# A change to a kernel

A Trainium2 kernel in raw Bass. Each change is traced through the code before it is run; then its result is given, and at the end why.

## The inputs

From the reference program:

~~~python
kernel_name = 'mk_early_fusion_d2_tok_img512_r4_1bf166'
~~~

The reference program's inputs, by name, type and shape:

~~~text
x: float32 [32, 3, 96, 96]
txt: float32 [32, 77, 128]
L0_tok_W_main: float32 [64, 768]
L0_tok_b_main: float32 [64]
L0_tok_W_sx: float32 [16, 768]
L0_tok_b_sx: float32 [16]
L0_tok_W_sy: float32 [16, 768]
L0_tok_b_sy: float32 [16]
L0_tok_ln_g: float32 [128]
L0_tok_ln_b: float32 [128]
L0_attn_qkv1_w: float32 [128, 384]
L0_attn_qkv2_w: float32 [128, 384]
L0_attn_proj_w: float32 [128, 128]
L0_attn_conv1_w: float32 [16, 6]
L0_attn_conv1_b: float32 [16]
L0_attn_conv2_w: float32 [4, 16]
L0_attn_conv2_b: float32 [4]
L0_attn_chain_logit: float32 []
L0_ffn_Wg: float32 [128, 8]
L0_ffn_W1: float32 [8, 128, 256]
L0_ffn_b1: float32 [8, 256]
L0_ffn_W2: float32 [8, 256, 128]
L0_ffn_b2: float32 [8, 128]
L1_attn_Wq: float32 [128, 128]
L1_attn_bq: float32 [128]
L1_attn_Wk: float32 [128, 128]
L1_attn_bk: float32 [128]
L1_attn_Wv: float32 [128, 128]
L1_attn_bv: float32 [128]
L1_attn_Wo: float32 [128, 128]
L1_attn_bo: float32 [128]
L1_attn_rel_k: float32 [137, 16]
L1_attn_rel_v: float32 [137, 16]
L1_ffn_router_w: float32 [128, 8]
L1_ffn_router_b: float32 [8]
L1_ffn_Wi: float32 [8, 128, 512]
L1_ffn_Wh: float32 [8, 128, 512]
L1_ffn_b: float32 [8, 512]
L1_ffn_Wo: float32 [8, 128, 128]
L1_ffn_bo: float32 [8, 128]
~~~

## The kernel

This version passes the check below. Parts that the changes do not touch are left out, as marked.

~~~python
from contextlib import ExitStack, contextmanager
import numpy as np
import concourse.bass as bass
from concourse import mybir
F32 = mybir.dt.float32
F16 = mybir.dt.float16
ALU = mybir.AluOpType
ACT = mybir.ActivationFunctionType
AX_X = mybir.AxisListType.X
B = 32
NT = 36
TX = 77
N = NT + TX
D = 128
# ... lines 15 to 18 left out
HB = 4
class Steps:
    def __init__(self, engine, sem, loop=0, per=0):
        self.engine, self.sem, self.base, self.per, self.n = engine, sem, loop * per, per, 0
# ... lines 23 to 49 left out
def after(engine, sem, count):
    if count > 0:
        engine.wait_ge(sem, count)
def ln_tiles(ph, tag, parts):
    return {n: ph.sb(f"{tag}_{n}", [parts, B, 6] if n == "stats" else [parts, B])
            for n in ("stats", "sum", "diff", "var", "std", "rstd", "offset")}
def ln_variance(dve, steps, t, images, var_ready):
    st = t["stats"][:, images]
    dve.tensor_tensor(t["sum"][:, images], st[:, :, 1], st[:, :, 4], ALU.add).then_inc(steps.sem, 1)
    dve.tensor_tensor(t["diff"][:, images], st[:, :, 1], st[:, :, 4], ALU.subtract).then_inc(steps.sem, 1)
    steps.n += 2
    steps.done(dve.tensor_tensor(t["var"][:, images], st[:, :, 2], st[:, :, 5], ALU.add))
    steps.done(dve.scalar_tensor_tensor(t["diff"][:, images], t["diff"][:, images], D / 4.0, t["diff"][:, images], ALU.mult, ALU.mult))
    dve.tensor_tensor(t["var"][:, images], t["diff"][:, images], t["var"][:, images], ALU.add).then_inc(var_ready, 1)
def ln_scale(dve, steps, t, images, scale_ready):
    steps.done(dve.reciprocal(t["rstd"][:, images], t["std"][:, images]))
    dve.scalar_tensor_tensor(t["offset"][:, images], t["sum"][:, images], -0.5, t["rstd"][:, images], ALU.mult, ALU.mult)\
# ... lines 67 to 73 stand in the diff
        if hn is None:
            hn = ph.sb("hn", [N, B, D])
        t = ln_tiles(ph, "ln", N)
        names = "stats_done var_ready std_ready scale_ready dve_step by_act by_dve turned moved gated".split()
        s = {n: ph.sem(n) for n in names}
        def images(g):
            return slice(M * g, M * g + M)
        with ph.block() as block:
            @block.vector
            def _(dve):
                steps = Steps(dve, s["dve_step"])
                def statistics(g, which):
# ... lines 86 to 103 stand in the diff
            def _(pe):
                def gate_products(k):
                    if k == 0:
                        pe.wait_ge(gate_in, gate_count)
                    pe.wait_ge(s["moved"], k + 1)
                    for i in range(4):
# ... lines 110 to 122 stand in the diff
                            if gate is not None and b // 4 >= 2:
                                gate_products(b // 4 - 2)
                if gate is not None:
                    gate_products(2 * G - 2)
                    gate_products(2 * G - 1)
                    pe.wait_ge(s["gated"], 2 * G)
# ... lines 129 to 150 stand in the diff
    with Phase(nc, "front") as ph:
        sb = ph.sb
        xv, xh = sb("xv", [128, 3, B * 6, CW]), sb("xh", [128, 3, B, CW, 6])
        w_main, w_x, w_y = sb("w_main", [128, 2, 3, 64]), sb("w_x", [128, PARTS, 3, 32]), sb("w_y", [128, PARTS, 3, 32])
        bias, gain, shift = sb("bias", [D, 1]), sb("gain", [NT, D]), sb("shift", [NT, D])
        tokT, tok = sb("tokT", [D, 2, COLS]), sb("tok", [NT, 2, M, D])
        hn = sb("hn", [N, 2, M, D])
        tok_ln, row_ln = ln_tiles(ph, "tok", NT), ln_tiles(ph, "row", N)
        names = ("weights_in small_in tokens_made tokT_ready tok_turned tok_stats tok_var tok_std tok_scale tok_normed gained h_ready "
                 "row_stats row_var row_std row_scale row_normed row_turned hT_ready tok_step row_step").split()
# ... lines 161 to 163 left out
        def images(g):
            return slice(M * g, M * g + M)
        with ph.block() as block:
            @block.sync
            def _(sp):
                sp.dma_start(w_x[:], dram["tok_w_x"]).then_inc(s["weights_in"], 16)
                for g in range(G):
                    rows = slice(6 * M * g, 6 * M * (g + 1))
# ... lines 172 to 175 left out
                    sp.dma_start(xh[:, :, images(g)], dram["x_h"][:, :, images(g)]).then_inc(x_in[g], 16)
                    if g == 0:
                        sp.dma_start(bias[:], dram["tok_bias"]).then_inc(s["small_in"], 16)
                        sp.dma_start(gain[:], dram["tok_gain"].partition_broadcast(NT)).then_inc(s["small_in"], 16)
                        sp.dma_start(shift[:], dram["tok_shift"].partition_broadcast(NT)).then_inc(s["small_in"], 16)
                    sp.dma_start(h[NT:N, images(g), :], dram["txt"][images(g)].rearrange("b t d -> t b d")).then_inc(txt_in[g], 16)
# ... lines 182 to 185 left out
            def _(pe):
                def embed(g, steps):
                    for i in steps:
                        p, c = (1, 2, 0, 3)[i // 3], i % 3
                        rows = slice(6 * M * g, 6 * M * (g + 1))
                        x_v = xv[:, c, rows, p:p + 11:2]
                        x_h = xh[:, c, images(g), p:p + 11:2, :]
                        first, last = i == 0, i == 11
                        if i < 6:
                            for j in range(2):
                                pe.matmul(ps[32 * j:32 * j + 32, g % 2, 0:COLS], w_main[:, p - 1, c, 32 * j:32 * j + 32], x_v,
                                          start=first, stop=i == 5)
                        pe.matmul(ps[64:96, g % 2, 0:COLS], w_x[:, p, c, :], x_v, start=first, stop=last)
                        mm = pe.matmul(ps[96:128, g % 2, 0:COLS], w_y[:, p, c, :], x_h, start=first, stop=last)
                    if last:
                        mm.then_inc(s["tokens_made"], 1)
                def turn_tokens(g):
                    pe.wait_ge(s["tokT_ready"], g + 1)
                    after(pe, s["tok_normed"], M * (g - 1))
                    for i in range(M):
                        tr = pe.transpose(ps[0:NT, 2 + 2 * (g % 2) + i // 4, i % 4 * D:(i % 4 + 1) * D],
                                          tokT[:, g % 2, i * NT:(i + 1) * NT], ident[:])
                    tr.then_inc(s["tok_turned"], 1)
                def turn_rows(g):
                    for half in range(2):
                        after(pe, s["hT_ready"], 2 * (g - 1) + half + 1)
                        for i in range(4 * half, 4 * half + 4):
                            pe.wait_ge(s["row_normed"], M * g + i + 1)
                            tr = pe.transpose(ps[:, 6 + half, i % 4 * N:(i % 4 + 1) * N], hn[:, g % 2, i, :], ident[0:N, 0:N])
                        tr.then_inc(s["row_turned"], 1)
# ... lines 216 to 228 left out
            def _(act):
                def move_tokens(g):
                    act.wait_ge(s["tokens_made"], g + 1)
                    after(act, s["tok_turned"], g - 1)
                    act.activation(tokT[:, g % 2], ps[:, g % 2, 0:COLS], ACT.Identity, bias=bias[:]).then_inc(s["tokT_ready"], 1)
                def root(g, t, parts, var, std):
                    act.wait_ge(s[var], g + 1)
                    act.activation(t["std"][:, images(g)], t["var"][:, images(g)], ACT.Sqrt, bias=eps[0:parts], scale=1.0 / D)\
                       .then_inc(s[std], 1)
                def norm_tokens(g):
                    act.wait_ge(s["tok_scale"], g + 1)
                    after(act, s["h_ready"], g - 1)
                    for i in range(M):
                        b = M * g + i
                        act.activation(tok[:, g % 2, i, :], ps[0:NT, 2 + 2 * (g % 2) + i // 4, i % 4 * D:(i % 4 + 1) * D], ACT.Identity,
                                       bias=tok_ln["offset"][:, b:b + 1], scale=tok_ln["rstd"][:, b:b + 1]).then_inc(s["tok_normed"], 1)
                def norm_rows(g):
                    act.wait_ge(s["row_scale"], g + 1)
                    after(act, s["row_turned"], 2 * (g - 1))
                    for i in range(M):
                        b = M * g + i
                        act.activation(hn[:, g % 2, i, :], h[:, b, :], ACT.Identity, bias=row_ln["offset"][:, b:b + 1],
                                       scale=row_ln["rstd"][:, b:b + 1]).then_inc(s["row_normed"], 1)
                def move_rows(g):
                    for half in range(2):
                        act.wait_ge(s["row_turned"], 2 * g + half + 1)
                        b = M * g + 4 * half
                        act.activation(hT[:, b:b + 4, :], ps[:, 6 + half, 0:4 * N].rearrange("p (b n) -> p b n", n=N),
                                       ACT.Copy).then_inc(s["hT_ready"], 1)
# ... lines 258 to 276 left out
            def _(dve):
                tok_steps, row_steps = Steps(dve, s["tok_step"]), Steps(dve, s["row_step"])
                def tok_stats(g):
# ... lines 280 to 283 left out
                    dve.wait_ge(s["tok_stats"], M * (g + 1))
                def row_stats(g, which):
                    for i in which:
                        dve.bn_stats(row_ln["stats"][:, M * g + i, :], h[:, M * g + i, :]).then_inc(s["row_stats"], 1)
                def gains(g):
                    dve.wait_ge(s["tok_normed"], M * (g + 1))
                    x = tok[:, g % 2]
                    dve.tensor_tensor(x, x, gain[:].unsqueeze(1).broadcast_to([NT, M, D]), ALU.mult).then_inc(s["gained"], 1)
# ... lines 292 to 296 left out
                for g in range(G + 1):
# ... lines 298 to 307 left out
                    if g:
                        row_stats(g - 1, range(3, M))
                        dve.wait_ge(s["row_stats"], M * g)
# ... lines 311 to 313 left out
                    if g:
                        dve.wait_ge(s["row_std"], g)
# ... lines 316 to 318 left out
def logic_attention(nc, h, hT, ps, ident, eps, dram, room):
    W = H * N
    R, G, C = 16, 7, 6
    RING, SAVED = 8, 5
    UNITS, STEPS, PAIRS = 15, 8, 4
    HALF = HB * N
    PV, FIRST = N + DK, 6
    CA, CB, GA, X, Y = 0, 2, 4, 6, 7
    SCORED = {0: ((0, 0), (0, 1)), 1: ((1, 0), (1, 1)), 2: ((2, 0),), 3: ((2, 1),), 4: ((3, 0),), 5: ((3, 1),)}
    maps = nc.dram_tensor("la_maps", (SAVED, N, C, W), F32, kind="Internal").ap()
    with Phase(nc, "la") as ph:
# ... lines 330 to 348 left out
        rows, ln = room[:, 0:B * D].rearrange("p (b d) -> p b d", b=B), ln_tiles(ph, "ln", N)
        S, ST = sb("S", [N, 4, 2, W]), sb("ST", [N, 2, W])
# ... lines 351 to 353 left out
        gate = sb("gate", [N, 4, W])
# ... lines 355 to 378 left out
        def banks(bank, parts=N):
# ... lines 380 to 393 left out
        with ph.block() as block:
# ... lines 395 to 458 left out
            def _(pool):
                def shift(z, i):
# ... lines 461 to 463 left out
                    pool.tensor_tensor(P[:, z % 2, i, :, 0:N], by_head(S[:, z % 4, i]), per_head(top[:, i]),
                                       ALU.subtract).then_inc(s["shifted"], 1)
# ... lines 466 to 484 left out
            def _(pe):
# ... lines 486 to 543 left out
                def turn_softmax(f, i):
# ... lines 545 to 548 left out
                    for hd in range(H):
                        tr = pe.transpose(ps[0:N, (CB, CA)[i] + hd // HB, col(hd % HB)], P[:, f % 2, i, hd, 0:N], ident[0:N, 0:N])
                    tr.then_inc(s["PT_made"], 1)
                def values(f):
                    pe.wait_ge(s["S_out"], 2 * min(f + 2, B))
                    pe.matmul(ps[0:N, X, 0:2 * D], hT[:, f, :], w_v[:], start=True, stop=True).then_inc(s["V_made"], 1)
# ... lines 555 to 570 left out
                def turn_mix(e):
# ... lines 572 to 575 left out
                    for hd in range(H):
                        tr = pe.transpose(ps[0:N, GA + hd // HB, col(hd % HB)], mix[:, e % 2, col(hd)], ident[0:N, 0:N])
                    tr.then_inc(s["ET_made"], 1)
# ... lines 579 to 589 left out
                def base(e):
                    pe.wait_ge(s["ET_ready"], e + 1)
                    after(pe, s["added"], e)
                    after(pe, s["S_out"], 2 * min(e + 6, B))
                    attend(Y, V1[:, e % 5], ET[:]).then_inc(s["base_made"], 1)
                def project(b):
# ... lines 596 to 599 left out
                    for side, w in enumerate((w_n, w_m)):
                        for t in range(2):
                            mm = pe.matmul(ps[:, GA, col(2 * side + t)], w[:, t, :], hT[:, b, :], start=True, stop=True)
# ... lines 603 to 606 left out
                def turn_rows(k):
                    pe.wait_ge(s["rows_ready"], TURNS.index(k) + 1)
                    if k == 0:
                        pe.wait_ge(s["hid_ready"], UNITS * B)
                    elif k == 4:
                        pe.wait_ge(s["ET_ready"], B)
                    elif k == 6:
                        pe.wait_ge(s["ych_ready"], B)
                    elif k == 7:
                        pe.wait_ge(s["added"], B)
                    for i in range(4):
                        tr = pe.transpose(ps[:, k, i * N:(i + 1) * N], rows[:, 4 * k + i, :], ident[0:N, 0:N])
                    tr.then_inc(s["rows_turned"], 1)
                def gate_rows(k):
                    pe.wait_ge(s["rows_moved"], TURNS.index(k) + 1)
                    for i in range(4):
# ... lines 623 to 630 stand in the diff
                            chain(p + 1)
                        if ok(p):
                            conv(p, g)
                        if ok(p) and g:
                            gates(p, g - 1)
                        if ok(p + 3):
                            for i, part in SCORED.get(g, ()):
# ... lines 638 to 647 left out
                    if p == B:
                        for four in range(4):
                            turn_rows(four)
# ... lines 651 to 654 left out
                    if p == B + 1:
                        turn_rows(6)
# ... lines 657 to 664 left out
                turn_rows(4)
                turn_rows(5)
                gate_rows(6)
                gate_rows(4)
                turn_rows(7)
# ... lines 670 to 673 left out
            def _(act):
                def units(c, u):
# ... lines 676 to 681 left out
                    act.activation(hid[:, u % 4, 0:n], ps[:, bank:bank + n, 0:HALF], ACT.Gelu_apprx_tanh, bias=b1[:])\
                       .then_inc(s["hid_ready"], 1)
                def open_gates(c, pair):
                    act.wait_ge(s["gate_made"], STEPS * c + 2 * pair + 2)
                    after(act, gates_in[pair % 2], 64 * ((PAIRS * c + pair) // 2))
                    act.activation(opened[:, pair % 2], ps[:, GA:GA + 2, 0:HALF], ACT.Tanh, bias=b2[:], scale=0.5)\
                       .then_inc(s["opened_ready"], 1)
                def turned_scores(z, i):
# ... lines 690 to 692 left out
                    act.activation(as_scored(ST[:, i]), scored(z, i), ACT.Copy).then_inc(s["ST_out"], 1)
                def raise_mix(m):
                    act.wait_ge(s["mixed"], m + 1)
                    act.activation(mix[:, m % 2], mix[:, m % 2], ACT.Exp, scale=0.5).then_inc(s["E_raised"], 1)
                def raise_scores(z):
                    act.wait_ge(s["shifted"], 2 * z + 2)
                    x = P[:, z % 2].rearrange("p i h n -> p (i h) n")[:, :, 0:N]
                    act.activation(x, x, ACT.Exp).then_inc(s["P_raised"], 1)
                def raise_difference(c):
                    act.wait_ge(s["abs_ready"], c + 1)
                    act.activation(soft[:], soft[:], ACT.Exp, scale=-1.0).then_inc(s["abs_raised"], 1)
                def softplus(c):
                    act.wait_ge(s["abs_raised"], c + 1)
                    act.activation(soft[:], soft[:], ACT.Ln, bias=one[0:N]).then_inc(s["soft_logged"], 1)
                def log_right(f):
                    act.wait_ge(s["prod_made"], 2 * f + 1)
                    act.activation(two(Cr[:, f % 3]), banks(CB), ACT.Ln, bias=tiny[0:N]).then_inc(s["ln_ready"], 1)
                def log_left(f):
# ... lines 711 to 714 left out
                    act.activation(Cl[:, 0:FIRST * N].rearrange("p (k h n) -> p k h n", k=2, n=N), x[:, :, :, 0:N],
                                   ACT.Ln, bias=tiny[0:N]).then_inc(s["ln_ready"], 1)
                    act.wait_ge(s["T_ready"], 2 * f + 2)
                    x = ps[0:N, X, 0:2 * PV].rearrange("p (h n) -> p h n", n=PV)
                    act.activation(Cl[:, FIRST * N:W].rearrange("p (h n) -> p h n", n=N), x[:, :, 0:N],
                                   ACT.Ln, bias=tiny[0:N]).then_inc(s["tail_logged"], 1)
                def root(n, images):
                    act.wait_ge(s["row_var"], n + 1)
                    act.activation(ln["std"][:, images], ln["var"][:, images], ACT.Sqrt, bias=eps[0:N], scale=1.0 / D)\
                       .then_inc(s["row_std"], 1)
                def scale_rows(k):
                    act.wait_ge(s["row_scale"], 1)
                    if k == 0:
                        act.wait_ge(s["tail_made"], B)
                    for b in range(4 * k, 4 * k + 4):
                        a = act.activation(rows[:, b, :], h[:, b, :], ACT.Identity, bias=ln["offset"][:, b:b + 1],
                                           scale=ln["rstd"][:, b:b + 1])
                    a.then_inc(s["rows_ready"], 1)
                def move_rows(k):
                    act.wait_ge(s["rows_turned"], TURNS.index(k) + 1)
                    act.activation(hT[:, 4 * k:4 * k + 4, :], ps[:, k, 0:4 * N].rearrange("p (b n) -> p b n", n=N),
                                   ACT.Copy).then_inc(s["rows_moved"], 1)
                act.wait_ge(consts_in, ALL_IN)
                signal(act, act.activation(w_chain[:], w_chain[:], ACT.Tanh, scale=0.5), s["act_setup"], 1)
                act.wait_ge(s["dve_setup"], 6)
# ... lines 740 to 782 left out
                act.wait_ge(s["rows_moved"], 8)
            @block.vector
            def _(dve):
# ... lines 786 to 895 left out
                def add_output(e):
                    dve.wait_ge(s["out_made"], e + 1)
                    dve.tensor_tensor(h[:, e, :], ps[0:N, Y, 256:256 + D], h[:, e, :], ALU.add).then_inc(s["added"], 1)
                steps = Steps(dve, s["ln_step"])
                def row_statistics(lo, hi):
                    dve.wait_ge(s["added"], hi)
                    for b in range(lo, hi):
                        dve.bn_stats(ln["stats"][:, b, :], h[:, b, :]).then_inc(s["row_stats"], 1)
                def row_variance(images):
                    dve.wait_ge(s["row_stats"], images.stop)
                    ln_variance(dve, steps, ln, images, s["row_var"])
                def row_scale(n, images):
                    dve.wait_ge(s["row_std"], n + 1)
                    ln_scale(dve, steps, ln, images, s["row_scale"])
                def setup(i, instruction):
                    signal(dve, instruction, s["dve_setup"], i)
# ... lines 912 to 921 left out
                for p in PERIODS:
# ... lines 923 to 925 left out
                    if p == B:
                        row_scale(0, slice(0, EARLY))
# ... lines 928 to 948 left out
                    if p == B - 1:
                        row_statistics(0, EARLY)
                        row_variance(slice(0, EARLY))
# ... lines 952 to 965 left out
                        projected(p + 4)
                    if ok(e):
                        add_output(e)
                row_statistics(B - 1, B)
                row_variance(slice(EARLY, B))
                row_scale(1, slice(EARLY, B))
                dve.wait_ge(s["row_scale"], 2)
# ... lines 973 to 979 stand in the diff
    with Phase(nc, "ec") as ph:
        sb = ph.sb
        hn = room[:, 0:B * D].rearrange("p (b d) -> p b d", b=B)
        w1, b1 = sb("w1", [D, E, F]), sb("b1", [128, E, 2])
        w2, b2 = sb("w2", [128, E, 2, D]), sb("b2", [128, E, D])
        place_no = sb("place_no", [N, PLACES])
        consts_in = ph.sem("consts_in")
# ... lines 987 to 994 left out
        gate, place = sb("gate", [N, B, E]), sb("place", [N, B, E])
        peak, total, inv = sb("peak", [N, B]), sb("total", [N, B]), sb("inv", [N, B])
        rows = sb("rows", [128, 2, N])
        left, best = sb("left", [128, 2, N]), sb("best", [128, 2, 4, 8])
        above, equal, rank = sb("above", [128, 2, N]), sb("equal", [128, 2, N]), sb("rank", [128, 2, N])
        room, ones = sb("room", [128, 2]), sb("ones", [128, N])
        hot, weighted = sb("hot", [N, 2, E, Q, PLACES]), sb("weighted", [N, 2, E, Q, PLACES])
        chosen_x = sb("chosen_x", [D, 2, E, HALF, PLACES])
# ... lines 1003 to 1009 stand in the diff
        def images(q):
            return slice(Q * q, Q * q + Q)
        with ph.block() as block:
            @block.tensor
            def _(pe):
                def gather(q):
                    pe.wait_ge(s["hot_ready"], q + 1)
                    after(pe, s["chosen_x_ready"], q)
                    for i in range(Q):
                        mm = pe.matmul(ps[:, i // 2, i % 2 * 256:(i % 2 + 1) * 256], hn[:, Q * q + i, :], hot[:, q % 2, :, i, :],
                                       start=True, stop=True)
                    mm.then_inc(s["gathered"], 1)
                def turn(q):
                    pe.wait_ge(s["weighted_ready"], q + 1)
                    after(pe, s["back_ready"], q)
                    for e in range(E):
                        tr = pe.transpose(ps[:, 2 + e // HB, e % HB * N:(e % HB + 1) * N],
                                          weighted[:, q % 2, e].rearrange("p i s -> p (i s)"), ident[0:N, 0:N])
                    tr.then_inc(s["turned"], 1)
                def first(n):
                    k, e = n // E, n % E
                    if e == 0:
                        pe.wait_ge(s["chosen_x_ready"], GROUPS * (k + 1))
                    for c in range(2):
                        after(pe, s["hid_ready"], 2 * n - 1 + c)
                        pe.matmul(ps[:, 4 + c, 0:HALF * TOP], w1[:, e, c * 128:(c + 1) * 128], chosen_x[:, k, e, :, 0:TOP],
                                  start=True, stop=True).then_inc(s["hid_made"], 1)
                def second(n):
                    pe.wait_ge(s["hid_ready"], 2 * n + 2)
                    after(pe, s["out_ready"], n - 1)
                    for g in range(GROUPS):
                        for c in range(2):
                            mm = pe.matmul(ps[:, 6 + n % 2, g * D:(g + 1) * D], hid[:, n % 2, c, images(g)].rearrange("p i s -> p (i s)"),
                                           w2[:, n % E, c, :], start=(c == 0), stop=(c == 1))
                    mm.then_inc(s["out_made"], 1)
                def put_back(q):
                    k = q // GROUPS
                    bank = 4 if q in (5, 7) else 0
                    pe.wait_ge(s["out_ready"], E * (k + 1))
                    pe.wait_ge(s["back_ready"], 2 * GROUPS)
                    pe.wait_ge(s["chosen_x_ready"], 2 * GROUPS)
                    after(pe, s["added"], q if q < 5 else q - 1)
                    for e in range(E):
                        for i in range(Q):
                            rows_of = slice(32 * i, 32 * i + 32)
# ... lines 1055 to 1057 left out
                pe.wait_ge(s["gate_ready"], 1)
                for k in range(2):
                    tr = pe.transpose(ps[:, 1, k * N:(k + 1) * N], gate[:, k * HALF:(k + 1) * HALF, :].rearrange("p b e -> p (b e)"),
                                      ident[0:N, 0:N])
                tr.then_inc(s["rows_made"], 1)
                def turn_back(k):
                    pe.wait_ge(s["chosen"], k + 1)
                    pe.transpose(ps[0:N, 6 + k, 0:128], rank[:, k, :], ident[:]).then_inc(s["turned_back"], 1)
                turn_back(0)
                for q in range(GROUPS):
# ... lines 1068 to 1070 left out
                for n in range(2 * E):
                    first(n)
                    if n:
                        second(n - 1)
                    if n == 1:
                        turn_back(1)
                    if n % 2 and n < E:
                        gather(GROUPS + n // 2)
# ... lines 1079 to 1087 stand in the diff
                    act.wait_ge(s["gathered"], q + 1)
                    act.activation(chosen_x[:, q // GROUPS, :, images(q % GROUPS), :].rearrange("p e i s -> p i e s"),
                                   ps[:, 0:2, :].rearrange("p k (i e s) -> p (k i) e s", e=E, s=PLACES), ACT.Copy)\
                       .then_inc(s["chosen_x_ready"], 1)
                def raise_hidden(n):
                    for c in range(2):
                        act.wait_ge(s["hid_made"], 2 * n + c + 1)
                        after(act, s["out_made"], n - 1)
                        act.activation(hid[:, n % 2, c, :, 0:TOP], ps[:, 4 + c, 0:HALF * TOP].rearrange("p (i s) -> p i s", s=TOP),
                                       ACT.Gelu, bias=b1[:, n % E, c:c + 1]).then_inc(s["hid_ready"], 1)
                act.wait_ge(s["shifted"], 1)
                act.activation(gate[:], gate[:], ACT.Exp).then_inc(s["raised"], 1)
                for q in range(GROUPS):
                    take_chosen(q)
                act.wait_ge(s["hid_zero"], 1)
                for n in range(2 * E):
# ... lines 1104 to 1109 stand in the diff
            @block.vector
            def _(dve):
                steps = Steps(dve, s["dve_step"])
                def one_hot(q):
                    after(dve, s["gathered"], q - 1)
                    after(dve, s["weighted_ready"], q - 1)
                    shape = [N, E, Q, PLACES]
                    x = hot[:, q % 2]
                    signal(dve, dve.tensor_tensor(x, place[:, images(q), :].rearrange("p i e -> p e i").unsqueeze(3).broadcast_to(shape),
                                                  place_no[:].unsqueeze(1).unsqueeze(1).broadcast_to(shape), ALU.is_equal),
                           s["hot_ready"], q + 1)
                    after(dve, s["turned"], q - 1)
                    dve.tensor_tensor(weighted[:, q % 2], x, gate[:, images(q), :].rearrange("p i e -> p e i").unsqueeze(3).broadcast_to(shape),
                                      ALU.mult).then_inc(s["weighted_ready"], 1)
                def take_back(q):
                    dve.wait_ge(s["turned"], q + 1)
                    dve.tensor_copy(back[:, q].rearrange("p (k e) n -> p k (e n)", k=2), ps[:, 2:4, 0:HB * N]).then_inc(s["back_ready"], 1)
                def take_result(n):
                    k, e = n // E, n % E
                    dve.wait_ge(s["out_made"], n + 1)
                    dve.tensor_tensor(result[:, GROUPS * k:GROUPS * (k + 1), e, :], ps[:, 6 + n % 2, :].rearrange("p (g d) -> p g d", d=D),
                                      b2[:, e, :].unsqueeze(1).broadcast_to([128, GROUPS, D]), ALU.add).then_inc(s["out_ready"], 1)
                def add(q):
                    bank = 4 if q in (5, 7) else 0
                    dve.wait_ge(s["put_back"], q + 1)
                    part = h[:, images(q), :]
                    dve.tensor_tensor(part, ps[0:N, bank:bank + Q, 0:D], part, ALU.add).then_inc(s["added"], 1)
# ... lines 1137 to 1139 left out
                dve.tensor_tensor(gate[:].rearrange("p (k i) e -> p k i e", i=4), scores,
                                  by_bank.unsqueeze(3).broadcast_to([N, B // 4, 4, E]), ALU.subtract).then_inc(s["shifted"], 1)
                dve.wait_ge(s["raised"], 1)
                steps.done(dve.tensor_reduce(total[:], gate[:], AX_X, ALU.add))
                steps.done(dve.reciprocal(inv[:], total[:]))
                signal(dve, dve.tensor_tensor(gate[:], gate[:], inv[:].unsqueeze(2).broadcast_to(wide), ALU.mult), s["gate_ready"], 1)
                dve.wait_ge(s["rows_made"], 1)
                steps.done(dve.tensor_copy(rows[:], ps[:, 1, 0:2 * N].rearrange("p (k n) -> p k n", k=2)))
                steps.done(dve.tensor_copy(left[:], rows[:]))
                def choose(k):
# ... lines 1150 to 1156 left out
                    steps.done(dve.tensor_reduce(room[:, k:k + 1], above[:, k, :], AX_X, ALU.add))
                    steps.done(dve.tensor_scalar(room[:, k:k + 1], room[:, k:k + 1], -1.0, float(TOP), ALU.mult, ALU.add))
                    steps.done(dve.tensor_tensor_scan(rank[:, k, :], ones[:], equal[:, k, :], 0.0, ALU.mult, ALU.add))
                    steps.done(dve.scalar_tensor_tensor(equal[:, k, :], rank[:, k, :], room[:, k:k + 1], equal[:, k, :],
# ... lines 1161 to 1163 left out
                    dve.tensor_tensor(rank[:, k, :], rank[:, k, :], above[:, k, :], ALU.mult).then_inc(s["chosen"], 1)
                def places(k):
                    dve.wait_ge(s["turned_back"], k + 1)
                    signal(dve, dve.tensor_copy(place[:, k * HALF:(k + 1) * HALF, :],
                                                ps[0:N, 6 + k, 0:128].rearrange("p (b e) -> p b e", e=E)), s["place_ready"], k + 1)
# ... lines 1169 to 1172 left out
                for q in range(GROUPS):
                    if q + 1 < GROUPS:
# ... lines 1175 to 1178 left out
                one_hot(GROUPS)
                for n in range(E):
                    take_result(n)
                    if n % 2 == 0:
                        take_back(GROUPS + n // 2)
                        if n < E - 2:
                            one_hot(GROUPS + n // 2 + 1)
# ... lines 1186 to 1192 stand in the diff
    J = 2 * N - 1
    W = H * N
    SCALE_COLS = 2
    G4 = -(-N // 4)
    CHUNK = 8
    CHUNKS = -(-N // CHUNK)
    HALVES = ((0, 16), (16, G4))
    Q4 = 4
    SETS = 3
    with Phase(nc, "ra") as ph:
# ... lines 1203 to 1209 left out
        rows = [(b_v, "ra_b_v"), (b_out, "ra_b_out")]
        ALL_IN = 16 * (len(loads) + len(rows))
        consts_in = ph.sem("consts_in")
        with ph.block() as block:
            @block.sync
            def _(sp):
                for tile, name in loads:
# ... lines 1217 to 1223 stand in the diff
        V = sb("V", [N, B, D])
        top, total, inv = sb("top", [N, 2, H]), sb("total", [N, 2, H]), sb("inv", [N, 2, H])
        q = q_room[:].rearrange("p (t b n) -> p t b n", t=2, b=B)
        kT = k_room[:, 0:B * N].rearrange("p (b n) -> p b n", b=B)
        z = hT[0:N].rearrange("p b n -> p (b n)").rearrange("p (i w) -> p i w", i=4)
        Y2_AT, SEL_AT = (N + 1) * DK, (N + 1) * DK + 16 * H * B
        rel_v = q_room[0:N, 0:Y2_AT]
# ... lines 1231 to 1233 left out
        yT = hT[:].rearrange("p b n -> p (b n)").rearrange("p (i w) -> p i w", i=8)
        names = ("tables_in bias_set bias_added q_made kv_made q_ready kv_ready far_made far_act far_dve half_made scores_made top_ready "
                 "raised inv_ready normed turned weights_ready y2_made y2_act y2_dve pick_made pick_act "
                 "pick_dve near_made yT_half yT_ready out_made added").split()
# ... lines 1238 to 1240 left out
        def slot(part, t):
            return slice((2 * part + t) * N, (2 * part + t + 1) * N)
        def by_head(x):
            return x.rearrange("p (h n) -> p h n", h=H)
        with ph.block() as block:
            @block.sync
            def _(sp):
                sp.wait_ge(s["scores_made"], B)
                for part in (slice(0, N - 1), slice(N - 1, N)):
# ... lines 1250 to 1261 left out
            def _(pe):
                def project(c):
# ... lines 1264 to 1266 left out
                    bank, images = 3 * (c % 2), hT[:, Q4 * c:Q4 * c + Q4, :].rearrange("p b n -> p (b n)")
                    pe.matmul(ps[:, bank, 0:Q4 * N], w_q[:], images, start=True, stop=True).then_inc(s["q_made"], 1)
                    pe.matmul(ps[:, bank + 1, 0:Q4 * N], w_k[:], images, start=True, stop=True)
                    for i in range(Q4):
                        mm = pe.matmul(ps[0:N, bank + 2, i * D:(i + 1) * D], hT[:, Q4 * c + i, :], w_v[:], start=True, stop=True)
                    mm.then_inc(s["kv_made"], 1)
                def far_scores(u):
# ... lines 1274 to 1276 left out
                    for i, at in enumerate(queries(u)):
                        for j in range(4):
                            rows4 = slice(32 * j, 32 * j + 32)
# ... lines 1280 to 1282 left out
                def distances(b):
                    if b >= SETS:
                        pe.wait_ge(s["raised"], b - SETS + 1)
                    for bank in range(2):
                        for part in range(2):
                            for t in range(2):
                                pe.matmul(ps[0:N, 2 * (b % SETS) + bank, slot(part, t)], weights[:, 4 * part + 2 * bank + t, b, :],
                                          ident[0:N, 0:N], start=(part == 0 and t == 0), stop=False, skip_group_check=True)
# ... lines 1291 to 1300 left out
                def turn(b):
# ... lines 1302 to 1304 left out
                    for hd in range(H):
                        part, bank, t = hd // 4, hd // 2 % 2, hd % 2
                        place_of = 4 * bank + 2 * part + t
                        tr = pe.transpose(ps[0:N, 6 + hd // HB, hd % HB * N:(hd % HB + 1) * N],
                                          z[:, b % 4, place_of * N:(place_of + 1) * N], ident[0:N, 0:N])
                    tr.then_inc(s["turned"], 1)
# ... lines 1311 to 1344 left out
                def outputs(c):
                    pe.wait_ge(s["yT_ready"], c + 1)
                    if c >= 2:
                        pe.wait_ge(s["added"], c - 1)
# ... lines 1349 to 1398 left out
            def _(act):
# ... lines 1400 to 1407 left out
                for u in range(CHUNKS):
                    act.wait_ge(s["far_made"], u + 1)
                    act.activation(*far_out(u, 0), ACT.Copy).then_inc(s["far_act"], 1)
                for b in range(B):
# ... lines 1412 to 1414 left out
                    if b >= 4:
                        act.wait_ge(s["turned"], b - 3)
                    for place_of in range(H):
                        bank, at = place_of // HB, place_of % HB * N
                        a = act.activation(z[:, b % 4, place_of * N:(place_of + 1) * N],
                                           ps[0:N, 2 * (b % SETS) + bank, at:at + N], ACT.Exp,
                                           bias=top[:, b % 2, place_of:place_of + 1],
                                           accum_out=total[:, b % 2, place_of:place_of + 1])
                    a.then_inc(s["raised"], 1)
                for v in range(0, 15, 2):
# ... lines 1425 to 1430 left out
                    act.activation(*far_values_out(v), ACT.Copy).then_inc(s["y2_act"], 1)
# ... lines 1432 to 1436 left out
            def _(dve):
# ... lines 1438 to 1443 left out
                def invert(b):
                    dve.wait_ge(s["raised"], b + 1)
                    after(dve, s["normed"], b - 1)
                    dve.reciprocal(inv[:, b % 2], total[:, b % 2]).then_inc(s["inv_ready"], 1)
                def weights_out(b):
                    dve.wait_ge(s["turned"], b + 1)
# ... lines 1450 to 1461 left out
                def add(c):
                    dve.wait_ge(s["out_made"], c + 1)
                    part = h[:, Q4 * c:Q4 * c + Q4, :]
                    dve.tensor_tensor(part, ps[0:N, 3 * (c % 2) + 2, :].rearrange("p (b d) -> p b d", d=D), part,
                                      ALU.add).then_inc(s["added"], 1)
# ... lines 1467 to 1502 left out
def lstm_experts(nc, h, hT, ps, ident, eps, dram, out):
    E, K, T = 8, 2, B
# ... lines 1505 to 1514 left out
    with Phase(nc, "ls") as ph:
# ... lines 1516 to 1534 left out
        bias = sb("bias", [D, E, 4])
# ... lines 1536 to 1562 left out
        with ph.block() as block:
# ... lines 1564 to 1617 left out
            def _(pe):
# ... lines 1619 to 1625 left out
                def turn(g, at, m, made):
                    for i, k in enumerate(range(1, 4) if g else range(1)):
                        tr = pe.transpose(ps[:, 6, at + i * N:at + (i + 1) * N], m[:, rows_of(k)].rearrange("p t e k -> p (t e k)"),
                                          ident[0:N, 0:N])
                    tr.then_inc(made, 1)
# ... lines 1631 to 1640 left out
                pe.wait_ge(s["hot_ready"], 1)
# ... lines 1642 to 1686 left out
            def _(act):
# ... lines 1688 to 1692 left out
                def weights_out(g):
# ... lines 1694 to 1697 left out
                    act.activation(turned_w_parts[:, 0, ks, :], x, ACT.Copy).then_inc(s["w_high"], 1)
# ... lines 1699 to 1701 left out
                def hT_high(c):
                    lo, hi = PARTS_OF[c]
                    act.activation(by_part[:, 0, lo:hi, 0:N], hT[:, lo:hi, :], ACT.Copy).then_inc(s["hT_high"], 1)
                def gate(n, j):
# ... lines 1706 to 1714 left out
                def high_part(q):
                    act.wait_ge(s["state_ready"], q + 1)
                    act.activation(state_parts[:, 0, q % P * 2:q % P * 2 + 2].rearrange("p e c -> p (e c)"), state[:],
                                   ACT.Copy).then_inc(s["high_ready"], 1)
                hT_high(0)
                act.wait_ge(w_in_loaded, 16)
                for p in range(P):
                    act.activation(w_in_parts[:, 0, pair_of(p)], w_in[:, pair_of(p)], ACT.Copy).then_inc(s["w_in_high"], 1)
# ... lines 1723 to 1728 left out
                for q in range(P * T):
# ... lines 1730 to 1746 left out
                    if t == 0:
                        if p == 0:
                            act.wait_ge(w_rec_loaded, 16)
                        act.activation(w_rec_parts[:, 0, pair_of(p)], w_rec[:, pair_of(p)], ACT.Copy).then_inc(s["w_rec_high"], 1)
# ... lines 1751 to 1761 left out
            def _(dve):
# ... lines 1763 to 1831 left out
                def chosen(g, k):
# ... lines 1833 to 1874 left out
                dve.tensor_copy(one_hot[:], ident[0:E * K, 0:E * K]).then_inc(s["hot_ready"], 1)
# ... lines 1876 to 1891 left out
                for q in range(P * T):
# ... lines 1893 to 1917 left out
                    if t == 2 and p == 0:
                        chosen(1, 0)
# ... lines 1920 to 1923 left out
                    if t == 3 and p == 1:
                        chosen(1, 1)
# ... lines 1926 to 1935 left out
def build(nc, dram, out):
    with ExitStack() as ctx:
# ... lines 1938 to 1940 left out
        hT = sb("hT", [D, B, N])
        ident = sb("ident", [128, 128])
        eps = sb("eps", [128, 1])
        ps = ctx.enter_context(nc.psum_tensor("ps", [128, 8, BANK], F32))
        const_in = ctx.enter_context(nc.semaphore("const_in"))
        eps_set = ctx.enter_context(nc.semaphore("eps_set"))
        with nc.Block() as block:
            @block.sync
            def _(sp):
                sp.dma_start(ident[:], dram["ident"]).then_inc(const_in, 16)
                sp.wait_ge(const_in, 16)
            @block.vector
            def _(dve):
                dve.memset(eps[:], LN_EPS).then_inc(eps_set, 1)
# ... lines 1955 to 1961 stand in the diff
    P = {}
    x = a["x"]
    cells = x.reshape(B, 3, 6, 2, 8, 12, 8)
    v = cells.transpose(3, 4, 6, 1, 0, 2, 5).reshape(128, 3, B * 6, 12)
    P["x_v"] = np.pad(v, ((0, 0), (0, 0), (0, 0), (1, 1)))
    cells = x.reshape(B, 3, 12, 8, 6, 2, 8)
    v = cells.transpose(5, 3, 6, 1, 0, 2, 4).reshape(128, 3, B, 12, 6)
# ... lines 1969 to 1987 left out
    P["ident"] = np.eye(128, dtype=np.float32)
# ... lines 1989 to 2031 left out
    gate = [0, 1, 3, 2]
# ... lines 2033 to 2043 left out
    dram = {k: nc.dram_tensor("in_" + k, v.shape, F32, kind="ExternalInput").ap() for k, v in arrays.items()}
# ... lines 2045 to 2048 left out
~~~

## The check

Each version is built for the chip and then run in the instruction-level simulator with its race detector on. The run must end, and the outputs must be finite and agree with the reference within bounds. A version can fail by a data race, a semaphore race, a deadlock, NaN or inf, wrong values, a read of memory that it has not written, or a refusal by the build. The simulator fills memory that was never written with NaN and refuses most reads of bytes that still belong to an earlier tile.

## Change 1, to the kernel above

~~~diff
--- before.py
+++ after.py
@@ -67,7 +67,7 @@
        .then_inc(scale_ready, 1)
 def scores_of(ps):
     return ps[0:N, :, 4 * N:4 * N + 32].rearrange("p k (i e) -> p k i e", e=8)
-def norm_and_turn(nc, name, h, hT, ps, ident, eps, hn=None, gate=None, gate_in=None, gate_count=0):
+def norm_and_turn(nc, name, h, hT, ps, ident, eps, hn=None, gate=None, gate_in=None, gate_count=0, first=0):
     M, G, BY_ACT = 8, B // 8, 6
     BY_DVE = M - BY_ACT
     with Phase(nc, name) as ph:
@@ -86,18 +86,18 @@
                     for i in which:
                         dve.bn_stats(t["stats"][:, M * g + i, :], h[:, M * g + i, :]).then_inc(s["stats_done"], 1)
                 def scale(g):
-                    dve.wait_ge(s["std_ready"], g + 1)
+                    dve.wait_ge(s["std_ready"], g + 1 - first)
                     ln_scale(dve, steps, t, images(g), s["scale_ready"])
-                    dve.wait_ge(s["scale_ready"], g + 1)
+                    dve.wait_ge(s["scale_ready"], g + 1 - first)
                     for b in range(M * g + BY_ACT, M * g + M):
                         dve.tensor_scalar(hn[:, b, :], h[:, b, :], t["rstd"][:, b:b + 1], t["offset"][:, b:b + 1],
                                           ALU.mult, ALU.add).then_inc(s["by_dve"], 1)
-                for g in range(G):
+                for g in range(first, G):
                     statistics(g, range(0, 3))
-                    if g:
+                    if g > first:
                         scale(g - 1)
                     statistics(g, range(3, M))
-                    dve.wait_ge(s["stats_done"], M * (g + 1))
+                    dve.wait_ge(s["stats_done"], M * (g + 1 - first))
                     ln_variance(dve, steps, t, images(g), s["var_ready"])
                 scale(G - 1)
             @block.tensor
@@ -110,13 +110,13 @@
                         mm = pe.matmul(ps[0:N, k, 4 * N + 8 * i:4 * N + 8 * i + 8], hT[:, 4 * k + i, :], gate[:],
                                        start=True, stop=True)
                     mm.then_inc(s["gated"], 1)
-                for g in range(G):
+                for g in range(first, G):
                     for i in range(M):
                         b = M * g + i
                         if i < BY_ACT:
-                            pe.wait_ge(s["by_act"], BY_ACT * g + i + 1)
+                            pe.wait_ge(s["by_act"], BY_ACT * (g - first) + i + 1)
                         else:
-                            pe.wait_ge(s["by_dve"], BY_DVE * g + i - BY_ACT + 1)
+                            pe.wait_ge(s["by_dve"], BY_DVE * (g - first) + i - BY_ACT + 1)
                         tr = pe.transpose(ps[:, b // 4, (b % 4) * N:(b % 4 + 1) * N], hn[:, b, :], ident[0:N, 0:N])
                         if b % 4 == 3:
                             tr.then_inc(s["turned"], 1)
@@ -129,22 +129,22 @@
             @block.scalar
             def _(act):
                 def root(g):
-                    act.wait_ge(s["var_ready"], g + 1)
+                    act.wait_ge(s["var_ready"], g + 1 - first)
                     act.activation(t["std"][:, images(g)], t["var"][:, images(g)], ACT.Sqrt, bias=eps[0:N], scale=1.0 / D)\
                        .then_inc(s["std_ready"], 1)
-                root(0)
-                for g in range(G):
-                    act.wait_ge(s["scale_ready"], g + 1)
+                root(first)
+                for g in range(first, G):
+                    act.wait_ge(s["scale_ready"], g + 1 - first)
                     for b in range(M * g, M * g + BY_ACT):
                         act.activation(hn[:, b, :], h[:, b, :], ACT.Identity, bias=t["offset"][:, b:b + 1],
                                        scale=t["rstd"][:, b:b + 1]).then_inc(s["by_act"], 1)
                     if g + 1 < G:
                         root(g + 1)
                     for k in range(2 * g, 2 * g + 2):
-                        act.wait_ge(s["turned"], k + 1)
+                        act.wait_ge(s["turned"], k + 1 - 2 * first)
                         act.activation(hT[:, 4 * k:4 * k + 4, :], ps[:, k, 0:4 * N].rearrange("p (b n) -> p b n", n=N),
                                        ACT.Copy).then_inc(s["moved"], 1)
-                act.wait_ge(s["moved"], B // 4)
+                act.wait_ge(s["moved"], B // 4 - 2 * first)
 def front(nc, h, hT, ps, ident, eps, dram, next_loads, w_chain, next_in):
     CW, M, G, PARTS = 14, 8, B // 8, 4
     COLS = M * NT
@@ -623,8 +623,9 @@
                         mm = pe.matmul(ps[0:N, k, 4 * N + 8 * i:4 * N + 8 * i + 8], hT[:, 4 * k + i, :], w_gate[:], start=True, stop=True)
                     mm.then_inc(s["gated"], 1)
                 pe.wait_ge(consts_in, ALL_IN)
-                pe.wait_ge(s["dve_setup"], 6)
                 for p in PERIODS:
+                    if p == 0:
+                        pe.wait_ge(s["dve_setup"], 6)
                     e, f = p - 2, p + 2
                     for g in range(STEPS):
                         if g == 0 and ok(p + 1):
@@ -973,7 +974,7 @@
                 for b in range(EARLY, B):
                     x = dve.tensor_scalar(rows[:, b, :], h[:, b, :], ln["rstd"][:, b:b + 1], ln["offset"][:, b:b + 1], ALU.mult, ALU.add)
                 x.then_inc(s["rows_ready"], 1)
-def expert_choice(nc, h, hT, ps, ident, dram, room):
+def expert_choice(nc, h, hT, ps, ident, eps, dram, room):
     E, F, TOP, PLACES = 8, 256, 2 * N // 8, 32
     HALF, Q = B // 2, 4
     GROUPS = HALF // Q
@@ -1003,7 +1004,8 @@
         back = sb("back", [128, 2 * GROUPS, E, N])
         hid = sb("hid", [128, 2, 2, HALF, PLACES])
         result = sb("result", [128, 2 * GROUPS, E, D])
-        names = ("shifted raised gate_ready rows_made chosen turned_back place_ready hot_ready weighted_ready "
+        ln = ln_tiles(ph, "ec_ln", N)
+        names = ("row_stats row_var row_std row_scale rows_ready rows_turned rows_moved shifted raised gate_ready rows_made chosen turned_back place_ready hot_ready weighted_ready "
                  "gathered chosen_x_ready turned back_ready hid_zero hid_made hid_ready out_made out_ready put_back added dve_step").split()
         s = {n: ph.sem(n) for n in names}
         wide = [N, B, E]
@@ -1079,9 +1081,18 @@
                         turn(GROUPS + n // 2)
                     if n % 2 and n > E:
                         put_back((n - E) // 2)
+                def turn_rows(q):
+                    pe.wait_ge(s["rows_ready"], q + 1)
+                    after(pe, s["rows_moved"], q - 1)
+                    for i in range(Q):
+                        tr = pe.transpose(ps[:, 6 + q % 2, i * N:(i + 1) * N], hn[:, Q * q + i, :], ident[0:N, 0:N])
+                    tr.then_inc(s["rows_turned"], 1)
                 second(2 * E - 1)
                 for q in range(GROUPS, 2 * GROUPS):
                     put_back(q)
+                    if q > GROUPS:
+                        turn_rows(q - GROUPS - 1)
+                turn_rows(GROUPS - 1)
             @block.scalar
             def _(act):
                 def take_chosen(q):
@@ -1104,6 +1115,20 @@
                     raise_hidden(n)
                     if n % 2 and n < E:
                         take_chosen(GROUPS + n // 2)
+                act.wait_ge(s["row_var"], 1)
+                act.activation(ln["std"][:, 0:HALF], ln["var"][:, 0:HALF], ACT.Sqrt, bias=eps[0:N], scale=1.0 / D).then_inc(s["row_std"], 1)
+                act.wait_ge(s["row_scale"], 1)
+                for q in range(GROUPS + 1):
+                    if q < GROUPS:
+                        for b in range(Q * q, Q * q + Q):
+                            a = act.activation(hn[:, b, :], h[:, b, :], ACT.Identity, bias=ln["offset"][:, b:b + 1],
+                                               scale=ln["rstd"][:, b:b + 1])
+                        a.then_inc(s["rows_ready"], 1)
+                    if q:
+                        act.wait_ge(s["rows_turned"], q)
+                        act.activation(hT[:, images(q - 1), :], ps[:, 6 + (q - 1) % 2, 0:Q * N].rearrange("p (b n) -> p b n", n=N),
+                                       ACT.Copy).then_inc(s["rows_moved"], 1)
+                act.wait_ge(s["rows_moved"], GROUPS)
             @block.gpsimd
             def _(pool):
                 pool.memset(hid[:], 0.0).then_inc(s["hid_zero"], 1)
@@ -1186,7 +1211,15 @@
                 for n in range(E, 2 * E):
                     take_result(n)
                     if n % 2 == 0:
-                        add((n - E) // 2)
+                        q = (n - E) // 2
+                        add(q)
+                        dve.wait_ge(s["added"], q + 1)
+                        for b in range(Q * q, Q * q + Q):
+                            dve.bn_stats(ln["stats"][:, b, :], h[:, b, :]).then_inc(s["row_stats"], 1)
+                dve.wait_ge(s["row_stats"], HALF)
+                ln_variance(dve, steps, ln, slice(0, HALF), s["row_var"])
+                dve.wait_ge(s["row_std"], 1)
+                ln_scale(dve, steps, ln, slice(0, HALF), s["row_scale"])
                 for q in range(GROUPS, 2 * GROUPS):
                     add(q)
 def relative_attention(nc, h, hT, ps, ident, eps, dram):
@@ -1217,7 +1250,7 @@
                     sp.dma_start(tile[:], dram[name]).then_inc(consts_in, 16)
                 for tile, name in rows:
                     sp.dma_start(tile[:], dram[name].partition_broadcast(N)).then_inc(consts_in, 16)
-        norm_and_turn(nc, "ra_norm", h, hT, ps, ident, eps)
+        norm_and_turn(nc, "ra_norm", h, hT, ps, ident, eps, first=2)
         weights = sb("weights", [N, H, B, N])
         q_room = sb("q_room", [128, 2 * B * N])
         k_room = sb("k_room", [128, 4 * G4 * B])
@@ -1955,7 +1988,7 @@
                 dve.wait_ge(eps_set, 1)
         with nc.sbuf_tensor("weights_or_rows", [N, 4 * H * (N + DK)], F32) as room:
             logic_attention(nc, h, hT, ps, ident, eps, dram, room)
-            expert_choice(nc, h, hT, ps, ident, dram, room)
+            expert_choice(nc, h, hT, ps, ident, eps, dram, room)
         relative_attention(nc, h, hT, ps, ident, eps, dram)
         lstm_experts(nc, h, hT, ps, ident, eps, dram, out)
 def host_layout(a):
~~~

### Trace

1. The hunks in order.
- `norm_and_turn` gains `first=0`. Its DVE, PE and ACT loops start at `first`, and the waits on `std_ready`, `scale_ready`, `stats_done`, `by_act`, `by_dve`, `var_ready`, `turned` and `moved` are reduced to match.
- `logic_attention` PE: the wait `dve_setup >= 6` moves from before the loop to `p == 0`.
- `expert_choice` gains `eps`, the `ec_ln` tiles and seven `row*` semaphores.
- PE: `turn_rows(q)` transposes `hn` into bank `6 + q % 2`, columns 0:452.
- ACT: Sqrt, rewrite of `hn` images 0..15, copies from banks 6/7 into `hT`.
- DVE: `bn_stats` after `add(0..3)`, then `ln_variance` and `ln_scale` on 0:16.
- `ra_norm` is called with `first=2`. `build` passes `eps`.

2. Counts of `norm_and_turn` with `first=2`, G=4, so g = 2, 3.
- `stats_done`: 8 after g=2 (wait 8), 16 after g=3 (wait 16).
- `var_ready`: `root(2)` waits 1, `root(3)` waits 2. `scale(2)` waits `std_ready` 1 and `scale_ready` 1; `scale(3)` waits 2.
- `by_act`: waits 1..6, then 7..12, against 12 increments. `by_dve`: 1, 2, then 3, 4, against 4.
- `turned`: four increments (b = 19, 23, 27, 31); k = 4..7 wait 1..4.
- `moved`: the final wait is 8 − 4 = 4, which matches.
`gate_products` is not rescaled, but this call passes no `gate`. Banks 4..7 and `hT` images 16..31 are written; images 0..15 must come from `expert_choice`. With `first=0` every expression equals the old one.

3. The moved `dve_setup` wait. `ok(p + 3)`, `f = p + 2` and `projected(p + 4)` look ahead, so `PERIODS` evidently starts below 0, and PE work of the negative periods now runs before the wait. Does that work read something that DVE setup writes? The printed calls there are `chain(p + 1)` at p = −1, with scores, `project`, `values` and `turn_softmax` probably near. ACT still has `act.wait_ge(s["dve_setup"], 6)` before its own loop, so anything on PE that waits on an ACT semaphore stays ordered after all six setup steps. Work that waits only on `consts_in` does not. ACT rewrites `w_chain` in place and signals `act_setup`; which engine waits on it is not printed. The setup instructions (lines 912 to 921) and the bodies of `chain`, the scores and the head of `project` are left out, so this cannot be settled from the printed lines.

4. DVE order in `expert_choice`. E=8, HALF=16, Q=4, GROUPS=4. For n = 8, 10, 12, 14, q = 0..3: `take_result(n)`, `add(q)`, wait `added >= q+1`, four `bn_stats`. The read of `h` after the add is closed by that wait. `row_stats` reaches 16 = HALF. `take_result(15)` precedes `ln_variance`, so `out_ready` is 16 before the new tail. `steps` continues the existing `dve_step` counter. `ln_scale` reads `sum`, covered by `steps.n += 2` and the following `steps.done`, and `std`, covered by `row_std >= 1`.

5. Is there a cycle? PE issues `put_back(0..3)` at n = 9, 11, 13, 15. `add(0)` at DVE n=8 waits for `put_back` 1, as before. PE tail: `second(15)`, `put_back(4)`, `put_back(5)`, `turn_rows(0)`, `put_back(6)`, `turn_rows(1)`, `put_back(7)`, `turn_rows(2)`, `turn_rows(3)`.
- `put_back(4)` needs `added` 4 and `out_ready` 16; `put_back(5)` needs `added` 4. Both are met before the DVE tail.
- ACT: `raise_hidden(15)` needs `first(15)`, which PE issues before its tail. Sqrt waits `row_var` 1, given without any PE tail work. DVE then gives `row_scale` 1.
- `turn_rows(0)` needs `rows_ready` 1 from ACT q=0, which needs only `row_scale`.
- `put_back(6)` needs `added` 5: `add(4)` follows `ln_scale` and needs `put_back` 5, already issued. `put_back(7)` needs `added` 6: `add(5)` needs `put_back` 6, issued.
- ACT q=1 increments `rows_ready` to 2, then waits `rows_turned` 1. q=2: ready 3, waits turned 2; `turn_rows(1)` needs ready 2 and sits behind `put_back(6)`, which needs only DVE. q=3: ready 4, waits turned 3; `turn_rows(2)` needs ready 3 and moved 1. q=4: waits turned 4; `turn_rows(3)` needs ready 4 and moved 2.
Every wait has a producer that is not behind it; `rows_moved` ends at 4.

6. PSUM banks 6 and 7. The previous users are `second(n)` as writer and `take_result(n)` as reader, last n=14 (bank 6) and n=15 (bank 7). Can `turn_rows(0)` overwrite before those reads end? `put_back(4)` has `pe.wait_ge(s["out_ready"], E * (k + 1))` with k=1, that is 16, ahead of it on PE, which closes both banks. Reuse: `turn_rows(2)` into bank 6 waits `rows_moved >= 1`, the copy of group 0; `turn_rows(3)` into bank 7 waits 2, the copy of group 1. 4·113 = 452 columns fit in 512.

7. Does `put_back(5)` or `put_back(7)` reach banks 6/7? `bank = 4 if q in (5, 7) else 0`, and `add` reads `ps[0:N, bank:bank + Q, 0:D]`. With Q=4 that is banks 4, 5, 6, 7, columns 0:128, one bank per image. The matmul line of `put_back` is left out, but `add` must read what it wrote, so `put_back(5)` and `put_back(7)` write banks 6 and 7. This corrects step 6: banks 6/7 have another user in the tail.

8. Follow it. PE: `put_back(5)` writes `ps[0:N, 6, 0:128]`; next comes `turn_rows(0)`, which writes bank 6 columns 0:452. Its waits are `rows_ready >= 1` and `after(pe, s["rows_moved"], -1)`, which emits nothing. The reader `add(5)` on DVE comes after `ln_scale` and `add(4)`. `rows_ready` 1 depends on `row_scale`, which precedes `add(4)` and `add(5)`, so it says nothing about `add(5)`. No wait on `added >= 6` stands before `turn_rows(0)`; the first is in `put_back(7)`. The PE write and the DVE read of bank 6, same bytes, are unordered. The Trainium skill, page "PSUM — Partial Sum Buffer", states that two engines on one bank and quadrant at once collide.

9. Further cases. `turn_rows(1)` writes bank 7 behind `put_back(6)`, which waits only `added` 5, so it also races `add(5)`. `put_back(7)` overwrites banks 6/7 with no wait on `rows_moved`, racing ACT's copies of groups 0 and 1. `turn_rows(2)` and `(3)` overwrite banks 6/7 with no wait for `add(7)`.

10. Remaining places. The `hn` rewrite of images 0..15 follows `gather(0..3)`, which ACT's own `gathered` waits cover. ACT reads `h` images 0..15 behind `row_scale`, disjoint from `add(4..7)`. The `ec_ln` tiles add 32·6·4 + 6·128 = 1536 bytes a partition; the total cannot be formed from the printed lines. Operands are fp32 and legal: ACT may read PSUM, and `eps` is set in `build`.

11. Weighing. The missing order between `turn_rows(0)` and `add(5)` on bank 6 holds on every schedule, as do the cases in step 9. The moved `dve_setup` wait would, if faulty, also show earlier, as a data race or as a read of memory that it has not written. No deadlock was found, and a refusal for space is a small possibility. The forecast is a data race in PSUM banks 6/7 in the tail of `expert_choice`, reported before wrong values could be compared.

Verdict before the run: it fails with a data race (chance of passing: 3 in 100).

### Result

The version failed with a data race.

~~~text
PsumBankConflict: PSUM bank conflict (core 0): DVE READ(ps) and the earlier PE WRITE(ps) both use PSUM bank 6, partitions 0-31, and nothing orders them: the earlier instruction is PE instruction #6520 and engine DVE is only synchronized with PE instructions through #6516.
Prior Instruction I-16743 :  PE Matmult out=[dt.float32@ps_set+3411:[[4096, 128], [1, 113]]] in=[dt.float32@ident_set:[[128, 113], [1, 113]], dt.float32@weights_or_rows_set+384:[[4128, 113], [1, 128]]] start_tensor_calc=True stop_tensor_calc=True is_transpose=True tile_size=(128, 128) tile_position=(0, 0)  update:S[ec_rows_turned]++1
Current Instruction I-17198 : DVE TensorTensor wait:S[ec_put_back]>=6 out=[dt.float32@h_set+2560:[[4096, 113], [1, 512]]] in=[dt.float32@ps_set+2048:[[4096, 113], [512, 4], [1, 128]], dt.float32@h_set+2560:[[4096, 113], [1, 512]]] op=AluOpType.add  update:S[ec_added]++1
~~~

## Trying a fix

Step 8 found it: DVE instruction I-17198, waiting `put_back` 6, is `add(5)`; PE I-16743 at 3411, bank 6 column 339, is the last transpose of `turn_rows(0)`. Keeping every `put_back` in banks 0 to 3 also closes step 9's cases and keeps the interleaving.

~~~diff
--- before.py
+++ after.py
@@ -1047,9 +1047,9 @@
                 def put_back(q):
                     k = q // GROUPS
-                    bank = 4 if q in (5, 7) else 0
+                    bank = 0
                     pe.wait_ge(s["out_ready"], E * (k + 1))
                     pe.wait_ge(s["back_ready"], 2 * GROUPS)
                     pe.wait_ge(s["chosen_x_ready"], 2 * GROUPS)
-                    after(pe, s["added"], q if q < 5 else q - 1)
+                    after(pe, s["added"], q)
                     for e in range(E):
                         for i in range(Q):
@@ -1156,5 +1156,5 @@
                                       b2[:, e, :].unsqueeze(1).broadcast_to([128, GROUPS, D]), ALU.add).then_inc(s["out_ready"], 1)
                 def add(q):
-                    bank = 4 if q in (5, 7) else 0
+                    bank = 0
                     dve.wait_ge(s["put_back"], q + 1)
                     part = h[:, images(q), :]
~~~

Banks 6 and 7 then belong to `turn_rows` alone after `out_ready` 16. Each `put_back(q)` reuses banks 0 to 3 only after `added` reaches q, so `add(q - 1)` has read them. No cycle arises: `add(4)` needs `put_back(4)`, already issued, and the later pairs follow alike. The left-out matmul line of `put_back` likely uses `bank`; that, and a fault hidden in later phases, are the remaining risks, both small. Chance of passing: 88 in 100.

The patched version passed the check.

The run confirms that the race is gone and that values agree; the patched version was not run on a chip. It also bears out the guess that `put_back`'s left-out line follows `bank`. The patch cures the fault and keeps the interleaved `turn_rows`. It gives up the bank alternation: `put_back(5)` now waits for `add(4)`, `put_back(6)` for `add(5)`, and `put_back(7)` for `add(6)`. No hunk was tested alone.

## Why change 1 failed

The Trainium skill, "PSUM — Partial Sum Buffer", gives the rule: two engines on one bank and quadrant at once collide, even on disjoint columns. The outputs on a chip could be wrong, depending on timing (not run): an overlap raises `PSUM_COLLISION`, and the first two transposes overwrite columns 0:128 if they land before the read. In the original kernel the next PE write to that bank was likely `put_back(7)`, which waits `added >= 6`.

The trace in hindsight. Steps 7 and 8 decided it and named the reported pair. Step 7 inferred the left-out `put_back` matmul from `add`; step 4 rested on the unprinted `Steps.done`.

False: step 6, "The previous users are `second(n)`… `take_result(n)`": they are `put_back(5)` and `add(5)`, as step 7 corrected. Step 5, `row_var` "given without any PE tail work": it follows `take_result(15)`, which needs `second(15)`; no cycle results. Step 3's "anything on PE that waits on an ACT semaphore stays ordered" is not false here: `act_setup` is signalled before ACT's `dve_setup` wait, but PE does not wait on it.

The patched version has none of step 9's races. It keeps the moved `dve_setup` wait and the `ec_ln` tiles, so space suffices and the simulator found no race there.

To carry over. When new accesses are inserted into a raw Bass phase on a PSUM bank that looks free, expand every multi-bank slice such as `bank:bank + Q` to list all users of that bank. Confirm that each user on another engine that touches the same quadrants is ordered against the new accesses, by a direct wait or through a chain of waits: the last reader before the new write, and the new reader before the next write.
